# A change to a kernel

A Trainium2 kernel in raw Bass. Each change is traced through the code before it is run; then its result is given, and at the end why.

## The inputs

From the reference program:

~~~python
kernel_name = 'mk_adaln_d2_jaxref_r8_f9ac0c'
~~~

The reference program's inputs, by name, type and shape:

~~~text
L0_attn_J: float32 [4, 1024, 128]
L0_attn_W_Q: float32 [128, 128]
L0_attn_W_K: float32 [128, 128]
L0_attn_gamma: float32 [128]
L0_attn_beta: float32 [128]
L0_ffn_gate_w: float32 [8, 128]
L0_ffn_gate_b: float32 [8]
L0_ffn_w1: float32 [8, 128, 512]
L0_ffn_b1: float32 [8, 512]
L0_ffn_w2: float32 [8, 512, 128]
L0_ffn_b2: float32 [8, 128]
L0_c: float32 [4, 128]
L0_wmod: float32 [128, 768]
L1_attn_W_emb: float32 [2048, 128]
L1_attn_W_anchor: float32 [64, 64]
L1_attn_W_out: float32 [128, 1024]
L1_attn_b_out: float32 [128]
L1_ffn_w1_w: float32 [512, 128]
L1_ffn_w1_s: float32 [512]
L1_ffn_w2_w: float32 [512, 128]
L1_ffn_w2_s: float32 [512]
L1_ffn_h1_w: float32 [512, 512]
L1_ffn_h1_s: float32 [512]
L1_ffn_h2_w: float32 [512, 512]
L1_ffn_h2_s: float32 [512]
L1_ffn_w3_w: float32 [128, 512]
L1_ffn_w3_s: float32 [128]
L1_c: float32 [4, 128]
L1_wmod: float32 [128, 768]
~~~

## The kernel

This version passes the check below. Parts that the changes do not touch are left out, as marked.

~~~python
import itertools
from contextlib import ExitStack
import concourse.bass as bass
from concourse import mybir
ALU = mybir.AluOpType
ACT = mybir.ActivationFunctionType
F32 = mybir.dt.float32
F32R = mybir.dt.float32r
I32 = mybir.dt.int32
U32 = mybir.dt.uint32
X = mybir.AxisListType.X
B, N, D = 4, 1024, 128
T = N // 128
G, GT = 2, 4
GW = GT * 128
E, HC = 8, 4
H, DH, A = 16, 64, 64
AC = H * A // 128
# ... lines 19 to 24 left out
NT = WIDE + HALVES
# ... lines 26 to 33 left out
TINY = 2.938737e-39
# ... lines 35 to 44 left out
class Events:
    def __init__(self, sem, jobs, by=1):
        self.sem, self.jobs, self.by = sem, list(jobs), by
        self.at = {job: i for i, job in enumerate(self.jobs)}
        self.raised = 0
    def credit(self):
        return len(self.jobs) * self.by
    def now(self, job, b):
        return self.sem, ((b + 1) * len(self.jobs) + self.at[job] + 1) * self.by
    def before(self, job, b):
        return self.sem, (b * len(self.jobs) + self.at[job] + 1) * self.by
    def raise_(self, job):
        assert self.jobs[self.raised % len(self.jobs)] == job, (job, self.jobs[self.raised % len(self.jobs)])
        self.raised += 1
        return self.sem, self.by
class Spans(Events):
# ... lines 61 to 64 left out
    def now(self, s, b):
        return self.sem, sum(len(spans(i)) for i in range(b)) + s + 1
    def raise_(self, s):
        at = self.raised - len(spans(0))
        assert s == (at % G if at >= 0 else self.raised), (s, self.raised)
        self.raised += 1
        return self.sem, 1
class Once:
    def __init__(self, sem, jobs):
        self.sem, self.jobs = sem, list(jobs)
# ... lines 75 to 78 left out
    def raise_(self, job):
        assert self.jobs[self.raised] == job, (job, self.jobs[self.raised])
        self.raised += 1
        return self.sem, 1
def build(nc, ins, out):
    ctx = ExitStack()
    with ctx:
        def sb(name, shape, dt=F32):
            return ctx.enter_context(nc.sbuf_tensor(name, shape, dt))
        def sem(name):
            return ctx.enter_context(nc.semaphore(name))
# ... lines 90 to 96 left out
        anch = sb("anch", [128, 2, H * A], F32R)
# ... lines 98 to 101 left out
        ident = sb("ident", [128, 128])
# ... lines 103 to 105 left out
        ones = sb("ones", [128, 1])
# ... lines 107 to 150 left out
        sel = sb("sel", [128, T, E], F32R)
        tot = sb("tot", [128, E], F32R)
        tsum = sb("tsum", [128, E])
        gap = sb("gap", [128, T])
# ... lines 155 to 160 stand in the diff
        arena_at = nc.sbuf_base
        sb("arena", [128, 104 * 256])
        def at(name, kb, shape, dt=F32):
            return nc.alloc_sbuf_tensor_at(name, shape, dt, offset=arena_at + kb * 1024)
        hid = at("hid", 0, [128, 2, HC, 2, GW], F32R)
        hidc = at("hidc", 88, [128, 1, HC, 2, GW], F32R)
        attnT = at("attnT", 0, [128, AC, N])
        ring = at("ring", 32, [128, 4, GW])
# ... lines 169 to 175 left out
        a_raw = at("a_raw", 0, [128, H * A])
# ... lines 177 to 210 left out
        misc = at("misc", 60, [128, 2, GW])
        tmp = at("tmp", 64, [128, 2, GW])
        cmat = at("cmat", 68, [128, AC, 128])
        xb = at("xb", 72, [128, 2, T, 128])
        yb = at("yb", 80, [128, TOP_K, T, 128])
        ps = ctx.enter_context(nc.psum_tensor("ps", [128, 8, 512], F32))
# ... lines 217 to 220 left out
        gs2, ts, cs, bs, tiles_ = range(G), range(T), range(HC), range(B), range(NT)
        bgs = [(b, g) for b in bs for g in gs2]
# ... lines 223 to 273 left out
        out_stored = [[sem(f"out_stored{i}{g}") for g in gs2] for i in range(2)]
        gathered = [sem(f"gathered{s}") for s in spans(0)]
        pe_res = Events(sem("pe_res"), [("A", 0), ("h3T", 0), ("A", 1), ("h3T", 1), ("F", 0), ("F", 1)])
        pe_h2T = Spans(sem("pe_h2T"))
        pe_logits = Events(sem("pe_logits"), ts)
        pe_maxT = Events(sem("pe_maxT"), ts)
# ... lines 280 to 286 stand in the diff
            return [(g, part)] if part == "y" else [(g, part, c) for c in cs]
        ffn_order = [(0, "ab"), (0, "h1"), (1, "ab"), (0, "h2"), (1, "h1"), (0, "y"), (1, "h2"), (1, "y")]
        pe_ffn = Events(sem("pe_ffn"), [j for o in ffn_order for j in ffn_jobs(*o)])
        act_hi = Events(sem("act_hi"), [(g, c) for g in gs2 for c in cs])
        act_y0 = Spans(sem("act_y0"))
        act_hT = Spans(sem("act_hT"))
        act_maxT = Events(sem("act_maxT"), ts)
        act_exp = Events(sem("act_exp"), ts)
        act_attnT = Events(sem("act_attnT"), [(t, h) for t in ts for h in range(2)])
        act_zs = Events(sem("act_zs"), ["z"])
        act_y = Events(sem("act_y"), [("A", 0), ("A", 1), ("F", 0), ("F", 1)])
        act_h3T = Events(sem("act_h3T"), gs2)
        hidden_order = [o for o in ffn_order if o[1] != "y"]
        act_ffn = Events(sem("act_ffn"), [(g, p, c) for g, p in hidden_order for c in cs])
        var, norm, root = {}, {}, {}
        for k in ("L1a", "L1b"):
            for n, d in (("dve_var", var), ("dve_norm", norm), ("pool_rs", root)):
                ev = Events(sem(f"{n}_{k}"), gs2) if k == "L1b" else Spans(sem(f"{n}_{k}"))
# ... lines 305 to 307 left out
        dve_hT = Events(sem("dve_hT"), [("ffn", 0), ("ffn", 1)])
        dve_hTa = Spans(sem("dve_hTa"))
        dve_split = Events(sem("dve_split"), [(g, p, c) for g, p in hidden_order for c in cs])
        dve_res = Events(sem("dve_res"), [(p, g) for p in "AF" for g in gs2])
        dve_max = Events(sem("dve_max"), ts)
        dve_rec = Events(sem("dve_rec"), ts)
        dve_attn = Events(sem("dve_attn"), ts)
        dve_srec = Events(sem("dve_srec"), ["s"])
        dve_c = Events(sem("dve_c"), range(4))
# ... lines 317 to 323 stand in the diff
        REST_PARTS = [(fab, 0), (fh1, 0), (fh1, 1024), (fh2, 0), (fh2, 1024), (fy, 0)]
        HT_BANKS = (6, 7, 0, 0)
        def hT_place(s, b):
            n = 128 * len(span(s, b))
# ... lines 328 to 331 left out
        set_free = {(0, "ab"): (pe_fin, ("O", 1)), (0, "h1"): (pe_fin, ("O", 1)),
# ... lines 333 to 358 left out
        def _(sp):
# ... lines 360 to 439 left out
            for j in range(NT + 2):
# ... lines 441 to 451 left out
                if j == LATE_LOADS:
                    load(w_emb[:, :], ins["w_emb"], l_emb)
                    load(w_oa[0:64, 0, 0:A], ins["w_anchor"], l_emb)
                    load(w_oa[64:128, :, :], ins["w_out"], l_emb)
            for b in bs:
                for g in gs2:
                    sp.wait_ge(*dve_res.now(("F", g), b))
                    load(by_tile(out[b])[:, g * GT:(g + 1) * GT, :], xb[:, b % 2, g * GT:(g + 1) * GT, :],
                         out_stored[b % 2][g])
            for i in range(2):
                for g in gs2:
                    sp.wait_ge(out_stored[i][g], 16 * B // 2)
        @block.gpsimd
        def _(pool):
            gp = nc.gpsimd
            gp.memset(ident[:, :], 0.0).then_inc(u_pool, 1)
            gp.memset(ones[:, :], 1.0).then_inc(u_pool, 1)
            gp.memset(ones_f[:, :], 1.0).then_inc(u_pool, 1)
            gp.memset(neghalf[:, :], -0.5).then_inc(u_pool, 1)
            gp.memset(oh_f[:, :], 0.0).then_inc(u_pool, 1)
            pool.wait_ge(u_pool, 5)
            gp.affine_select(out=ident[:, :], in_=ident[:, :], compare_op=ALU.not_equal, fill=1.0, base=0,
                             pattern=[[-1, 128]], channel_multiplier=1).then_inc(u_pool, 1)
            gp.affine_select(out=tri_f[:, :], in_=ones_f[:, :], compare_op=ALU.is_gt, fill=0.0, base=0,
                             pattern=[[1, 128]], channel_multiplier=-1).then_inc(u_pool, 1)
            for base in (0, -H):
                v = oh_f[:, :].rearrange("p (h a) -> p h a", h=H)
                gp.affine_select(out=v, in_=v, compare_op=ALU.not_equal, fill=1.0 if base else -1.0, base=base,
                                 pattern=[[-1, H], [0, A]], channel_multiplier=1).then_inc(u_pool, 1)
                pool.wait_ge(u_pool, 8 if base == 0 else 9)
            gp.memset(zeros[:, :, :], 0.0).then_inc(u_pool, 1)
            def rstd(k, b):
                pool.wait_ge(*dve_var[k].done(b))
                gp.tensor_tensor(rs[k][:, b, :], ve[k][:, :], neghalf[:, :], ALU.pow)\
                    .then_inc(*pool_rs[k].raise_(b))
            def scatter(b, part):
                pool.wait_ge(*act_h1.done((b, 1)))
                pool.wait_ge(*dve_pos.done(b))
                for t in part:
                    for k in range(TOP_K):
                        gp.indirect_dma_start(disp, bass.IndirectOffsetOnAxis(pos[:, b, k, t:t + 1].bitcast(U32), 0),
# ... lines 493 to 502 left out
            settled(gp.tensor_scalar(w_[:, 0:2, :], mj[:, 2], 0.0, 2.0, ALU.is_ge, ALU.mult))
            settled(gp.tensor_scalar(w_[:, 0:2, :], w_[:, 0:2, :], -1.0, None, ALU.add))
            settled(gp.tensor_tensor(w_[:, 2:4, :], w_[:, 0:2, :], mj[:, 2], ALU.mult))
            settled(gp.tensor_scalar(w_[:, 2:4, :], w_[:, 2:4, :], 0.25, None, ALU.max))
            settled(gp.tensor_tensor(mj[:, 2], w_[:, 0:2, :], w_[:, 2:4, :], ALU.mult))
            pool.wait_ge(l_ln, 32)
            settled(gp.tensor_tensor(r_[:, R_GG, :], mod[0:B, 0, 2, :], gb_rows[0:B, 0, :], ALU.mult))
            gp.tensor_tensor(r_[:, R_GBETA, :], mod[0:B, 0, 2, :], gb_rows[0:B, 1, :], ALU.mult).then_inc(pool_rows, 1)
# ... lines 511 to 515 left out
            gp.tensor_tensor(xa[:, 1], xa[:, 1], over_tiles(R_GBETA, 1, T), ALU.add).then_inc(pool_beta, 1)
# ... lines 517 to 519 left out
            for i in range(2):
                gp.tensor_tensor(parts[0][:, :, i, 1, :], raw[0][:, i], f(parts[0][:, :, i, 0, :]), ALU.subtract)\
# ... lines 522 to 526 left out
            def gather(b, places):
                for t, k in places:
# ... lines 529 to 531 left out
                    gp.indirect_dma_start(yb[:, k, t, :], None, ydisp,
                                          bass.IndirectOffsetOnAxis(ypos[:, b, k, t:t + 1].bitcast(U32), 0))\
                        .then_inc(gathered[s], 16)
            def rstd1(k, g, b):
                t_ = span_at(g, b) if k == "L1a" else slice(g * GT, (g + 1) * GT)
                pool.wait_ge(*var[k].now(g, b))
                gp.tensor_tensor(rs[k][:, 0, t_], ve[k][:, t_], neghalf[:, t_], ALU.pow).then_inc(*root[k].raise_(g))
            def modulate(s, b):
                pool.wait_ge(*norm["L1a"].now(s, b))
                h, n = hn[:, span_at(s, b), :], len(span(s, b))
                gp.tensor_tensor(h, h, over_tiles(R_C1A1, b, n), ALU.mult).then_inc(*pool_mul.raise_(s))
                pool.wait_ge(*pool_mul.now(s, b))
                gp.tensor_tensor(h, h, over_tiles(R_SA1, b, n), ALU.add).then_inc(*pool_h.raise_(s))
# ... lines 545 to 551 left out
            gather(0, places[0:8])
            prepared(0, 0)
            gather(0, places[8:10])
            prepared(1, 0)
# ... lines 556 to 562 stand in the diff
                if more:
# ... lines 564 to 575 stand in the diff
                        modulate(3, 0)
                    if more and t < T - 3:
                        gather(b + 1, places[2 * t:2 * t + 2])
                if more:
                    gather(b + 1, places[2 * (T - 3):])
                if more:
                    for g in gs2:
                        rstd1("L1a", g, b + 1)
                for g in gs2:
                    rstd1("L1b", g, b)
                if more:
                    pool.wait_ge(*dve_split.now((1, "ab", HC - 1), b))
                    for g in gs2:
                        modulate(g, b + 1)
        @block.scalar
        def _(act):
            sc = nc.scalar
            def copy(dst, src, scale=1.0):
                return sc.activation(dst, src, ACT.Copy, scale=scale)
            turns = itertools.cycle(range(4))
            def load_table(func):
                i = next(turns)
                sc.activation(unused[:, i:i + 1], ones[:, :], func)
            def from_psum(bank, dst, ev, job, func=ACT.Copy, n=GW, **kw):
                sc.activation(dst, ps[:, bank, 0:n], func, **kw).then_inc(*ev.raise_(job))
            def expert_hi(q):
# ... lines 602 to 604 left out
                copy(parts[q % 2][:, :, :, :, :].rearrange("p e w s n -> p w e s n")[:, :, :, 0, :], raw[q % 2][:, :, :, :])\
                    .then_inc(*w_hi.raise_(q))
            def normalize(k, src, dst, b, ev):
                act.wait_ge(*dve_nmr[k].done(b))
                for t in ts if b else range(GT, T):
                    last = sc.activation(dst[:, t, :], src[:, t, :], ACT.Identity, scale=rs[k][:, b, t:t + 1],
# ... lines 611 to 631 left out
            def gram_out(b):
# ... lines 633 to 635 left out
                copy(gs[:, :], ps[:, 1, 0:128]).then_inc(*act_gs.raise_(b))
# ... lines 637 to 649 left out
            def tanh(b):
# ... lines 651 to 653 left out
                sc.activation(th[:, :], gap[:, :], ACT.Tanh, scale=0.5).then_inc(*act_th.raise_(b))
            def raw_out(l):
                act.wait_ge(*pe_setup.done(f"raw{l}"))
                for j in range(2):
                    last = copy(mod[0:B, l, 3 * j:3 * j + 3, :].rearrange("p j d -> p (j d)"), ps[0:B, 2 + 2 * l + j, 0:384])
                last.then_inc(*act_raw.raise_(l))
            act.wait_ge(l_mod, 32)
            sc.activation(silu[:, :], silu[:, :], ACT.Silu).then_inc(u_silu, 1)
            act.wait_ge(u_pool, 5)
            load_table(ACT.Tanh)
            def first_half(b):
                for g in gs2:
                    h0T_out(b, g)
                for g in gs2:
# ... lines 668 to 679 left out
            for b in bs:
                zb_made(b)
                for g in gs2:
                    h1T_out(b, g)
                for g in gs2:
# ... lines 685 to 693 left out
            for i, (w, at_, n) in enumerate(L1_PARTS):
                copy(w[:, 0, :], ffn_raw[:, at_:at_ + n]).then_inc(*f_hi.raise_(i))
# ... lines 696 to 701 left out
            def gelu(j, c):
# ... lines 703 to 706 left out
                if c in ACT_HI:
                    if j >= 2:
                        act.wait_ge(*mp_s.done(j - 2))
                    sc.activation(ring[:, c, 0:n], ps[:, 2 + c, 0:n], ACT.Gelu, bias=bias)
                    from_psum(2 + c, hid[:, j % 2, c, 0, 0:n], ma_gelu, (j, c), ACT.Gelu, n, bias=bias)
                else:
                    from_psum(2 + c, ring[:, c, 0:n], ma_gelu, (j, c), ACT.Gelu, n, bias=bias)
# ... lines 714 to 731 left out
            def gates_scaled(b, s):
                act.wait_ge(*all_gathered(s, b))
                for t in span(s, b):
                    last = sc.activation(yb[:, 0, t, :], yb[:, 0, t, :], ACT.Copy, scale=wgt[:, b, 0, t:t + 1])
                last.then_inc(*act_y0.raise_(s))
            def hT_attn(b, s):
                bank, g, tok = hT_place(s, b)
                act.wait_ge(*pe_h2T.now(s, b))
                act.wait_ge(*pe_logits.before(T - 1, b))
                from_psum(bank, hTa[:, 0, g, tok], act_hT, s, n=128 * len(span(s, b)))
            def attnT_out(t, b):
                if t == 0:
# ... lines 744 to 751 stand in the diff
                    if c == 0:
                        act.wait_ge(*set_free[g, part][0].now(set_free[g, part][1], b))
                    act.wait_ge(*dve_prod.now((g, c), b))
                    copy(dst[:, c, 0, :], ring[:, 2 * (c % 2) + 1, :]).then_inc(*act_hi.raise_((g, c)))
                for c in cs:
                    act.wait_ge(*pe_ffn.now((g, "a" if part == "ab" else part, c), b))
                    if part == "ab":
                        if c >= 2:
                            act.wait_ge(*dve_prod.now((g, c - 2), b))
                        else:
                            act.wait_ge(*(dve_split.now((0, "h1", 2 * c), b) if g else pe_fin.now(("C", 3), b)))
                        sc.activation(ring[:, 2 * (c % 2), :], ps[:, ffn_bank(g, "a", c), :], ACT.Silu,
# ... lines 764 to 768 left out
                    else:
# ... lines 770 to 772 left out
                        if c in ACT_HI:
                            if c == 0 and (g, part) in set_free:
                                act.wait_ge(*set_free[g, part][0].now(set_free[g, part][1], b))
                            sc.activation(ring[:, c, :], ps[:, ffn_bank(g, part, c), :], ACT.Gelu, scale=fs[:, s:s + 1])
                            sc.activation(dst[:, c, 0, :], ps[:, ffn_bank(g, part, c), :], ACT.Gelu, scale=fs[:, s:s + 1])\
                                .then_inc(*act_ffn.raise_((g, part, c)))
                        else:
                            sc.activation(ring[:, c, :], ps[:, ffn_bank(g, part, c), :], ACT.Gelu, scale=fs[:, s:s + 1])\
# ... lines 781 to 783 left out
            def out_y(g, b):
                act.wait_ge(*pe_ffn.now((g, "y"), b))
                from_psum(ffn_bank(g, "y"), tmp[:, g, :], act_y, ("F", g), ACT.Copy, scale=col(GBS3, b))
            act.wait_ge(u_emb, 1)
            copy(a_raw[:, :], ps[:, 2:4, :].rearrange("p a n -> p (a n)"), scale=DH ** -0.5).then_inc(u_anch, 1)
            act.wait_ge(u_anch, 1)
            copy(anch[:, 0, :], a_raw[:, :]).then_inc(u_anch_hi, 1)
            load_table(ACT.Exp)
            act.wait_ge(u_emb, 2)
            copy(vout[:, 0:1024], ps[:, 4:6, :].rearrange("p a n -> p (a n)")).then_inc(u_vout, 1)
# ... lines 794 to 796 left out
            def maxT_out(t, b):
# ... lines 798 to 800 left out
                copy(mTs[:, :], ps[:, 1, 0:128]).then_inc(*act_maxT.raise_(t))
            maxT_out(0, 0)
            for b in bs:
                more = b + 1 < B
                for t in range(T + 2):
                    if b == 0 and t in (3, 5):
                        hT_attn(0, 2 + t // 5)
                    if 0 < t < T:
                        maxT_out(t, b)
                    if b == 0 and t == 1:
# ... lines 811 to 817 stand in the diff
                        attnT_out(t - 2, b)
                    if t < T:
# ... lines 820 to 826 stand in the diff
                        k0 = 2 + 2 * (t % 2)
                        sc.activation(ring[:, e0:e0 + 2, :], ps[:, k0:k0 + 2, :], ACT.Exp)\
                            .then_inc(*act_exp.raise_(t))
                    if b == 0 and t == 0:
# ... lines 831 to 833 left out
                if more:
                    for g in gs2:
                        gates_scaled(b + 1, g)
                for g in gs2:
                    act.wait_ge(*pe_fin.now(("O", g), b))
                    if g == 0:
                        act.wait_ge(*pe_res.before(("F", 1), b))
                    from_psum(2 + g, tmp[:, g, :], act_y, ("A", g), ACT.Identity, scale=col(GA1, b), bias=col(GABO, b))
# ... lines 842 to 848 stand in the diff
                def modulated():
                    act.wait_ge(*pe_res.now(("h3T", 1), b))
                    from_psum(0, misc[:, 1, :], act_h3T, 1, ACT.Identity, scale=col(C1B1, b), bias=col(SB1, b))
                hidden(0, "h1", b, modulated)
# ... lines 853 to 868 left out
        def _(dve):
# ... lines 870 to 873 left out
            def settle(own, ins_):
                chain = chains[own]
                chain[1] += 1
                ins_.then_inc(chain[0], 1)
                dve.wait_ge(chain[0], chain[1])
# ... lines 879 to 939 left out
            def centred(b):
# ... lines 941 to 944 left out
                v.scalar_tensor_tensor(pm[:, b % 2, :], ps[:, 1, 128:256], D ** -0.5, ident[:, :], ALU.mult, ALU.add)\
                    .then_inc(*dve_pm.raise_(b))
                dve.wait_ge(*dve_pm.done(b))
                settle(own, v.tensor_reduce(pmean[:, :], pm[:, b % 2, :], X, ALU.add))
# ... lines 949 to 956 left out
            def inner_stats(b):
                for g in gs2:
# ... lines 959 to 1013 left out
            SIZE, START, SHIFT, WIDE_AT, HALF_AT, PAST = 0, 1, 2, 3, 4, 5
            wide, half = slice(0, E), slice(E, 2 * E)
            def plan_tiles():
# ... lines 1017 to 1062 left out
                v.tensor_reduce(b2sel[:, :], ended[:, :, 0:E], X, ALU.add).then_inc(dve_meta, 1)
            def y_positions():
# ... lines 1065 to 1067 left out
                begin, step, from_, halves = mseg[:, WIDE_AT, wide], mseg[:, WIDE_AT, half], mseg[:, HALF_AT, wide], mseg[:, HALF_AT, half]
# ... lines 1069 to 1195 left out
            def split_expert(j, c):
# ... lines 1197 to 1201 left out
                if c in ACT_HI:
                    v.tensor_tensor(lo, ring[:, c, 0:n], f(hi), ALU.subtract).then_inc(*md_split.raise_((j, c)))
# ... lines 1204 to 1255 left out
            def residual(p, g, bank, b):
                x_ = xb[:, b % 2, g * GT:(g + 1) * GT, :]
                dve.wait_ge(*pe_res.now((p, g), b))
                v.tensor_tensor(x_, x_, ps[:, bank, :].rearrange("p (t d) -> p t d", t=GT), ALU.add)\
                    .then_inc(*dve_res.raise_((p, g)))
                if p == "A":
                    dve.wait_ge(*dve_res.now((p, g), b))
# ... lines 1263 to 1268 left out
            def hT_ffn(g, b):
# ... lines 1270 to 1272 left out
                split(b, hT[:, 0, g, :], hT[:, 1, g, :], misc[:, g, :], dve_hT, ("ffn", g))
            def neg_max(t, b):
                dve.wait_ge(*pe_logits.now(t, b))
# ... lines 1276 to 1280 left out
                settle(b, v.tensor_reduce(minus, ps[:, k0:k0 + 2, :].rearrange("p k (h a) -> p (k h) a", a=A), X, ALU.max,
                                          negate=True))
                settle(b, v.tensor_reduce(rounded, minus.unsqueeze(2), X, ALU.max, negate=True))
                both_ = f(m32[:, i, 0:4 * H]).rearrange("p (k h) -> p h k", k=2)[:, 0:H, :]
                v.tensor_reduce(f(m32[:, i, H:2 * H]), both_, X, ALU.add).then_inc(*dve_max.raise_(t))
            def exponentials(t):
                return ring[:, 2 * (t % 2):2 * (t % 2) + 2, :].rearrange("p k (h a) -> p (k h) a", a=A)
            def sums(t, b):
                dve.wait_ge(*act_exp.now(t, b))
                settle(b, v.tensor_reduce(lsum[:, :], exponentials(t), X, ALU.add))
                v.reciprocal(lrec[:, :], lsum[:, :]).then_inc(*dve_rec.raise_(t))
            def scaled(t, b):
                dve.wait_ge(*dve_rec.now(t, b))
                e = exponentials(t)
                to = e if t else misc[:, :, :].rearrange("p k (h a) -> p (k h) a", a=A)
                v.tensor_tensor(to, e, lrec[:, :].unsqueeze(2).broadcast_to([128, H, A]), ALU.mult)\
                    .then_inc(*dve_attn.raise_(t))
            def hidden(g, part, b, midway=None):
# ... lines 1299 to 1302 left out
                def remainder(c, slot):
                    v.tensor_tensor(dst[:, c, 1, :], ring[:, slot, :], f(dst[:, c, 0, :]), ALU.subtract)\
# ... lines 1305 to 1308 left out
                for c in cs:
                    dve.wait_ge(*act_ffn.now((g, part, c), b))
                    if part == "ab":
# ... lines 1312 to 1314 left out
                        elif g:
                            dve.wait_ge(*dve_split.now((0, "h1", 2 * c + 1), b))
                        slot = 2 * (c % 2) + 1
                        v.scalar_tensor_tensor(ring[:, slot, :], ps[:, ffn_bank(g, "b", c), :],
                                               fs[:, HC + c:HC + c + 1], ring[:, slot - 1, :], ALU.mult, ALU.mult)\
# ... lines 1320 to 1324 left out
                    else:
                        if c in ACT_HI:
                            remainder(c, c)
                        else:
                            split(b, dst[:, c, 0, :], dst[:, c, 1, :], ring[:, c, :], dve_split, (g, part, c))
# ... lines 1330 to 1332 left out
            v.tensor_reduce(rest[:, 0:1], rest[:, :], X, ALU.max).then_inc(*dve_setup.raise_("rest"))
            dve.wait_ge(*pe_setup.done("rest"))
            settle("rows", v.tensor_reduce(flag[:, :], ps[0:1, 0, 0:128], X, ALU.max))
# ... lines 1336 to 1351 left out
            for b in bs:
# ... lines 1353 to 1371 left out
                for t in range(4, T + 1):
                    if t < T:
                        neg_max(t, b)
                    if b == 0 and t == 4:
                        normalized("L1a", 3, 0)
                    if b == 0 and t == 5:
# ... lines 1378 to 1387 stand in the diff
                    dve.wait_ge(*pe_fin.now(("C", j), b))
                    src = ps[:, 2 + j, :].rearrange("p (k n) -> p k n", k=2)
                    for half in range(2):
                        p = slice(64 * half, 64 * half + 64)
                        last = v.tensor_tensor(cmat[p, 2 * j:2 * j + 2, :], src[p, :, half * 128:half * 128 + 128],
                                               srec[p, 2, 2 * j:2 * j + 2].unsqueeze(2).broadcast_to([64, 2, 128]),
                                               ALU.mult)
                    last.then_inc(*dve_c.raise_(j))
                if more:
                    for g in gs2:
                        combine(b + 1, g)
                residual("A", 0, 1, b)
# ... lines 1400 to 1405 left out
                residual("A", 1, 1, b)
# ... lines 1407 to 1424 left out
        def _(pe):
            te = nc.tensor
            def transposes(bank, srcs):
                for i, s in enumerate(srcs):
                    last_ = te.transpose(ps[:, bank, i * 128:(i + 1) * 128], s, ident[:, :])
                return last_
            def three(out_, w, x, first, last_, all_=True):
                te.matmul(out_, w(0), x(0), start=first, stop=False)
                if not all_:
                    return te.matmul(out_, w(0), x(1), start=False, stop=last_)
                te.matmul(out_, w(0), x(1), start=False, stop=False)
                return te.matmul(out_, w(1), x(0), start=False, stop=last_)
            def tiles(x, g):
                return [x[:, t, :] for t in range(g * GT, (g + 1) * GT)]
            def quarters(x):
                return [x[:, t * 128:(t + 1) * 128] for t in range(GT)]
# ... lines 1441 to 1445 left out
            def h0_back(b, g):
                pe.wait_ge(*act_h0T.done((b, g)))
                transposes(half_bank(g), quarters(h0T[:, b % 2, g, :])).then_inc(*pe_h0.raise_((b, g)))
            def gram(b):
                if b:
                    pe.wait_ge(*dve_pm.done(b - 1))
                for g in gs2:
                    pe.wait_ge(*act_h0.done((b, g)))
                    for t in range(g * GT, (g + 1) * GT):
                        last = te.matmul(ps[:, 1, 0:128], h0[:, t, :], h0[:, t, :], start=t == 0, stop=t == T - 1)
                last.then_inc(*pe_gram.raise_(b))
            def product(b):
                pe.wait_ge(*act_gs.done(b))
                te.matmul(ps[:, 1, 128:256], wwt[:, :], gs[:, :], start=True, stop=True).then_inc(*pe_P.raise_(b))
            def first_half(b):
                for g in gs2:
                    z_transposed(b, g)
                for g in gs2:
# ... lines 1464 to 1466 left out
            def rows_times(b, bank, mat, g, ev):
                for t in range(g * GT, (g + 1) * GT):
                    last = te.matmul(ps[:, bank + g, (t % GT) * 128:(t % GT + 1) * 128],
                                     h0T[:, b % 2, g, (t % GT) * 128:(t % GT + 1) * 128], mat, start=True, stop=True)
                last.then_inc(*ev.raise_((b, g)))
            def jn_raw(b):
# ... lines 1473 to 1475 left out
                for g in gs2:
                    rows_times(b, 2, pm[:, b % 2, :], g, pe_raw)
            def jn_centred(b, halves=gs2):
                pe.wait_ge(*dve_pcat.done(b))
                for g in halves:
# ... lines 1481 to 1487 left out
            def h1_back(b, g):
                pe.wait_ge(*act_h1T.done((b, g)))
                transposes(half_bank(g), quarters(h1T[:, b % 2, g, :])).then_inc(*pe_h1.raise_((b, g)))
            def gates(b):
                if b:
                    pe.wait_ge(*dve_rank.done(b - 1))
                for t in ts:
                    if t % GT == 0:
                        pe.wait_ge(*act_h1T.done((b, t // GT)))
                    last = te.matmul(ps[:, 6, t * E:(t + 1) * E],
# ... lines 1498 to 1515 left out
            for j, at_ in enumerate((1, 0)):
                last = te.matmul(ps[:, 1, j * B:(j + 1) * B], wm[:, 0, at_ * 128:(at_ + 1) * 128], silu[:, 0:4],
                                 start=True, stop=True)
            last.then_inc(*pe_setup.raise_("cols0"))
            for l in range(2):
                if l:
                    pe.wait_ge(l_mod1, 16)
                for j in range(2):
                    last = te.matmul(ps[0:B, 2 + 2 * l + j, 0:384], silu[:, 4 * l:4 * l + 4],
# ... lines 1525 to 1527 left out
            te.matmul(ps[:, 6, 0:128], wkq[:, 0, :], wkq[:, 1, :], start=True, stop=True).then_inc(*pe_setup.raise_("ww"))
            pe.wait_ge(u_pool, 7)
            for g in gs2:
                z_transposed(0, g)
            for g in gs2:
# ... lines 1533 to 1536 left out
            te.matmul(ps[:, 6, 0:256], ident[0:B, 0:1].broadcast_to([B, 128]),
# ... lines 1538 to 1542 left out
            for g in gs2:
                z_transposed(1, g)
            pe.wait_ge(*dve_setup.done("rows"))
            for j, (l, at_) in enumerate([(0, 4), (0, 3), (1, 2), (1, 4), (1, 3), (1, 5)]):
                te.transpose(ps[:, 6, j * B:(j + 1) * B], mod[0:B, l, at_, :], ident[0:B, 0:B])
            pe.wait_ge(*dve_setup.done("consts"))
            te.matmul(ps[:, 6, 128:256], ones_r[:, :], ltri[:, :], start=True, stop=True).then_inc(*pe_setup.raise_("cols"))
            for g in gs2:
# ... lines 1551 to 1554 left out
            for g in gs2:
# ... lines 1556 to 1559 left out
            for b in bs:
                if b:
                    if b + 1 < B:
                        jn_raw(b + 1)
                    for g in gs2:
# ... lines 1565 to 1568 left out
                for g in gs2:
# ... lines 1570 to 1573 left out
                if b + 2 < B:
                    for g in gs2:
                        z_transposed(b + 2, g)
                    for g in gs2:
# ... lines 1578 to 1582 left out
            te.matmul(ps[:, 6, COUNTS], ones_r[:, :], tot[:, :], start=True, stop=True).then_inc(pe_cnt, 1)
# ... lines 1584 to 1597 left out
            def second_product(j):
# ... lines 1599 to 1602 left out
                for c in cs:
                    pe.wait_ge(*md_split.done((j, c)))
                    last_ = three(ps[:, 6 + j % 2, 0:n], lambda i: wbuf[:, j % 3, 1, i, c * 128:(c + 1) * 128],
                                  lambda i: hid[:, j % 2, c, i, 0:n], c == 0, c == HC - 1)
                last_.then_inc(*mp_s.raise_(j))
            def y_transposed(j):
# ... lines 1609 to 1611 left out
                transposes(1, quarters(yT[:, j % 2, :])[0:width(j) // 128]).then_inc(*mp_y.raise_(j))
# ... lines 1613 to 1622 left out
            def h2_transposed(s, b):
                pe.wait_ge(*pool_h.now(s, b))
                if b:
                    pe.wait_ge(*(dve_res.now(("A", 1), b - 1) if s else act_h3T.now(1, b - 1)))
                elif s >= 2:
                    pe.wait_ge(*act_attnT.now((2 * s - 4, 0), b))
                transposes(hT_place(s, b)[0], [hn[:, t, :] for t in span(s, b)]).then_inc(*pe_h2T.raise_(s))
            def logits(t, b):
                pe.wait_ge(*dve_hTa.now(t // len(span(0, b)), b))
                pe.wait_ge(*(act_exp.now(t - 2, b) if t >= 2 else act_ffn.before((1, "h2", 2 * t + 1), b)))
                tok = slice((t % GT) * 128, (t % GT + 1) * 128)
                for h in range(2):
                    last_ = three(ps[:, 2 + 2 * (t % 2) + h, :], lambda i: hTa[:, i, t // GT, tok],
                                  lambda i: anch[:, i, h * 512:(h + 1) * 512], True, True)
                last_.then_inc(*pe_logits.raise_(t))
            def max_transposed(t, b):
                pe.wait_ge(*dve_max.now(t, b))
                if b and t == 0:
                    pe.wait_ge(*dve_hTa.now(1, b))
                if t >= 3:
                    pe.wait_ge(*act_attnT.now((t - 3, 1), b))
                transposes(1, [f(m32[:, t % 2, :])]).then_inc(*pe_maxT.raise_(t))
            def shift(t, b):
                pe.wait_ge(*act_maxT.now(t, b))
                for h in range(2):
                    last_ = te.matmul(ps[:, 2 + 2 * (t % 2) + h, :], mTs[:, :], onehot[:, h * 512:(h + 1) * 512],
                                      start=False, stop=True, skip_group_check=True)
                last_.then_inc(*pe_shift.raise_(t))
            def attention(t, h):
                return ring[:, 2 * (t % 2) + h, :] if t else misc[:, h, :]
            def gather(t, b):
                pe.wait_ge(*dve_attn.now(t, b))
                if t == 0:
                    pe.wait_ge(*(dve_res.before(("F", 1), b) if b else dve_hTa.now(1, b)))
                for h in range(2):
                    last_ = te.matmul(ps[:, 6 + h, :], hn[:, t, :], attention(t, h),
                                      start=t == 0, stop=t == T - 1)
                last_.then_inc(*pe_z.raise_(t))
            def attn_transposed(t, b):
                for h in range(2):
                    if t:
# ... lines 1664 to 1672 stand in the diff
                        pe.wait_ge(*dve_c.now(k // 2, b))
                    last_ = te.matmul(ps[:, 2 + g, :], cmat[:, k, :], attnT[:, k, g * GW:(g + 1) * GW],
                                      start=k == 0, stop=k == AC - 1)
                if AC - 1 in ks:
                    last_.then_inc(*pe_fin.raise_(("O", g)))
            def residual_transposed(p, g, bank, b):
                pe.wait_ge(*act_y.now((p, g), b))
                if p == "A":
                    pe.wait_ge(*(dve_res.now(("A", 0), b) if g else dve_srec.now("s", b)))
                transposes(bank, quarters(tmp[:, g, :])).then_inc(*pe_res.raise_((p, g)))
            def h3_transposed(g, b):
                pe.wait_ge(*norm["L1b"].now(g, b))
                if g:
                    pe.wait_ge(*act_h3T.now(0, b))
                transposes(0, quarters(misc[:, g, :])).then_inc(*pe_res.raise_(("h3T", g)))
            def bank_read(job, b):
                i = ffn_outs.index(job)
                if i < FFN_BANKS:
                    return act_y.now(("A", 1), b)
# ... lines 1692 to 1703 left out
            def hidden_layer(g, part, w, src, b, all_, midway=None):
                x = hset(sets[g, src])
                for pair in range(2):
                    if pair and midway:
                        midway()
                    for kc in cs:
                        pe.wait_ge(*dve_split.now((g, src, kc), b))
                        for o in (2 * pair, 2 * pair + 1):
# ... lines 1712 to 1714 left out
                            last_ = three(ps[:, ffn_bank(g, part, o), :], lambda i: w[:, i, at_:at_ + 128],
                                          lambda i: x[:, kc, i, :], kc == 0, kc == HC - 1, all_)
                            if kc == HC - 1:
                                last_.then_inc(*pe_ffn.raise_((g, part, o)))
            def last_layer(g, b, all_, midway=None):
                x = hset(sets[g, "h2"])
                pe.wait_ge(*bank_read((g, "y"), b))
                for kc in cs:
# ... lines 1723 to 1725 left out
                    last_ = three(ps[:, ffn_bank(g, "y"), :], lambda i: fy[:, i, kc * 128:(kc + 1) * 128],
                                  lambda i: x[:, kc, i, :], kc == 0, kc == HC - 1, all_)
                last_.then_inc(*pe_ffn.raise_((g, "y")))
            def ffn(b, more, all_):
# ... lines 1730 to 1741 left out
                if more:
                    logits(0, b + 1)
                    logits(1, b + 1)
# ... lines 1745 to 1750 left out
            te.transpose(ps[0:1, 0, 0:128], rest[:, 0:1], ident[:, :]).then_inc(*pe_setup.raise_("rest"))
# ... lines 1752 to 1754 left out
            for h in range(H):
                last = te.matmul(ps[:, 2 + h // 8, (h % 8) * A:(h % 8 + 1) * A],
                                 w_emb[0:64, h * 128:(h + 1) * 128], w_oa[0:64, 0, 0:A], start=True, stop=True)
            last.then_inc(u_emb, 1)
            for h in range(H):
                last = te.matmul(ps[:, 4 + h // 4, (h % 4) * 128:(h % 4 + 1) * 128],
# ... lines 1761 to 1769 left out
            def second_layer(all_):
                h2_transposed(0, 0)
                logits(0, 0)
                logits(1, 0)
# ... lines 1774 to 1776 left out
                for b in bs:
                    more = b + 1 < B
                    for t in range(T + 2):
                        if b == 0 and t in (3, 5):
                            h2_transposed(2 + t // 5, 0)
                        if t >= 2:
                            gather(t - 2, b)
                        if 0 < t < T:
                            max_transposed(t, b)
                        if t == 1 and b:
                            residual_transposed("F", 1, ffn_bank(1, "y"), b - 1)
                        if t >= 2:
                            attn_transposed(t - 2, b)
                        if 2 <= t + 1 < T:
# ... lines 1791 to 1806 stand in the diff
                                             vout[:, q * 256:(q + 1) * 256], start=True, stop=True)
                        last.then_inc(*pe_fin.raise_(("C", j)))
                    pe.wait_ge(*act_attnT.now((T - 1, 1), b))
                    outputs(0, range(AC), b)
                    outputs(1, range(1), b)
                    residual_transposed("A", 0, 1, b)
                    outputs(1, range(1, 7), b)
                    h3_transposed(0, b)
                    outputs(1, range(7, AC), b)
                    residual_transposed("A", 1, 1, b)
# ... lines 1817 to 1863 left out
~~~

## The check

Each version is built for the chip and then run in the instruction-level simulator with its race detector on. The run must end, and the outputs must be finite and agree with the reference within bounds. A version can fail by a data race, a semaphore race, a deadlock, NaN or inf, wrong values, a read of memory that it has not written, or a refusal by the build. The simulator fills memory that was never written with NaN and refuses most reads of bytes that still belong to an earlier tile.

## Change 1, to the kernel above

~~~diff
--- before.py
+++ after.py
@@ -155,6 +155,8 @@
         newton = sb("newton", [128, 2, T])
         th = sb("th", [128, T])
         m32 = sb("m32", [128, 2, 128], F32R)
+        part_sums = sb("part_sums", [128, AC, T])
+        colsum = sb("colsum", [128, AC])
         lsum = sb("lsum", [128, H])
         lrec = sb("lrec", [128, H])
         srec = sb("srec", [128, 3, AC])
@@ -280,7 +282,7 @@
         pe_shift = Events(sem("pe_shift"), ts)
         pe_z = Events(sem("pe_z"), ts)
         pe_attnT = Events(sem("pe_attnT"), [(t, h) for t in ts for h in range(2)])
-        pe_fin = Events(sem("pe_fin"), ["s"] + [("C", j) for j in range(4)] + [("O", g) for g in gs2])
+        pe_fin = Events(sem("pe_fin"), [("C", j) for j in range(4)] + [("O", g) for g in gs2])
         def ffn_jobs(g, part):
             if part == "ab":
                 return [(g, k, c) for c in cs for k in "ab"]
@@ -317,7 +319,6 @@
         dve_prod = Events(sem("dve_prod"), [(g, c) for g in gs2 for c in cs])
         pool_mul = Spans(sem("pool_mul"))
         pool_h = Spans(sem("pool_h"))
-        pool_asum = Events(sem("pool_asum"), range(1, T))
         every = [v for v in list(locals().values()) if isinstance(v, Events)]
         every = [v for i, v in enumerate(every) if v not in every[:i] and v not in ln_events] + ln_events
         u_rest = sem("rest_made")
@@ -556,7 +557,6 @@
             gather(0, places[10:14])
             for b in bs:
                 more = b + 1 < B
-                asum = misc[:, :, :].rearrange("p a n -> p (a n)")
                 if b == 0:
                     gather(0, places[14:16])
                     prepared(2, 0)
@@ -564,12 +564,6 @@
                     gather(b + 1, places[0:2])
                 for t in range(1, T):
                     pool.wait_ge(*dve_attn.now(t, b))
-                    if t == 1:
-                        pool.wait_ge(*pe_attnT.now((0, 1), b))
-                    else:
-                        pool.wait_ge(*pool_asum.now(t - 1, b))
-                    gp.tensor_tensor(asum, asum, ring[:, 2 * (t % 2):2 * (t % 2) + 2, :]
-                                     .rearrange("p a n -> p (a n)"), ALU.add).then_inc(*pool_asum.raise_(t))
                     if b == 0 and t == 1:
                         rstd1("L1a", 3, 0)
                     if b == 0 and t == 2:
@@ -744,8 +738,10 @@
                     act.wait_ge(*pe_ffn.before((1, "y"), b))
                 for h in range(2):
                     act.wait_ge(*pe_attnT.now((t, h), b))
-                    copy(attnT[:, 4 * h:4 * h + 4, t * 128:(t + 1) * 128],
-                         ps[:, h, :].rearrange("p (k n) -> p k n", k=4)).then_inc(*act_attnT.raise_((t, h)))
+                    for k in range(4):
+                        last = sc.activation(attnT[:, 4 * h + k, t * 128:(t + 1) * 128], ps[:, h, k * 128:(k + 1) * 128],
+                                             ACT.Copy, accum_out=part_sums[:, 4 * h + k, t:t + 1])
+                    last.then_inc(*act_attnT.raise_((t, h)))
             def hidden(g, part, b, midway=None):
                 dst = hset(sets[g, part])
                 def rounded_product(c):
@@ -811,7 +807,6 @@
                         gates_scaled(0, 2)
                     if t == T + 1:
                         act.wait_ge(*pe_z.now(T - 1, b))
-                        act.wait_ge(*pool_asum.now(T - 2, b))
                         act.wait_ge(*pe_attnT.now((T - 2, 1), b))
                         copy(ring[:, 0:2, :], ps[:, 6:8, :]).then_inc(*act_zs.raise_("z"))
                     if t >= 2:
@@ -820,7 +815,6 @@
                         act.wait_ge(*pe_shift.now(t, b))
                         if t >= 2:
                             act.wait_ge(*pe_attnT.now((t - 2, 1), b))
-                            act.wait_ge(*(pool_asum.now(t - 2, b) if t > 2 else dve_attn.now(0, b)))
                         else:
                             act.wait_ge(*dve_split.before((1, "h2", HC - 1), b))
                         e0 = 2 * (t % 2)
@@ -842,7 +836,7 @@
                     if g == 0:
                         load_table(ACT.Silu)
                         act.wait_ge(*pe_res.now(("h3T", 0), b))
-                        act.wait_ge(*pe_fin.now("s", b))
+                        act.wait_ge(*pe_attnT.now((0, 1), b))
                         from_psum(0, misc[:, 0, :], act_h3T, 0, ACT.Identity, scale=col(C1B1, b), bias=col(SB1, b))
                 hidden(0, "ab", b)
                 load_table(ACT.Gelu)
@@ -1378,10 +1372,10 @@
                         hT_attn(3, 0)
                     sums(t - 1, b)
                     scaled(t - 1, b)
-                dve.wait_ge(*pe_fin.now("s", b))
-                v.tensor_scalar(srec[:, 0, :], ps[:, 5, 0:AC], TINY, None, ALU.is_ge)
-                v.tensor_scalar(srec[:, 1, :], ps[:, 5, 0:AC], TINY, None, ALU.max).then_inc(*dve_srec.raise_("s"))
-                dve.wait_ge(*dve_srec.now("s", b))
+                dve.wait_ge(*act_attnT.now((T - 1, 1), b))
+                settle(b, v.tensor_reduce(colsum[:, :], part_sums[:, :, :], X, ALU.add))
+                v.tensor_scalar(srec[:, 0, :], colsum[:, :], TINY, None, ALU.is_ge)
+                settle(b, v.tensor_scalar(srec[:, 1, :], colsum[:, :], TINY, None, ALU.max))
                 settle(b, v.reciprocal(srec[:, 2, :], srec[:, 1, :]))
                 settle(b, v.tensor_tensor(srec[:, 2, :], srec[:, 2, :], srec[:, 0, :], ALU.mult))
                 for j in range(4):
@@ -1664,9 +1658,12 @@
                         pe.wait_ge(*act_attnT.now((t - 1, h), b))
                     if b == 0 and h == 0 and t in (1, 3):
                         pe.wait_ge(*dve_hTa.now(2 + t // 3, b))
-                    if h == 1 and t + 2 < T:
-                        pe.wait_ge(*act_maxT.now(t + 2, b))
-                    transposes(h, quarters(attention(t, h))).then_inc(*pe_attnT.raise_((t, h)))
+                    last_first = h == 1 and t + 2 < T
+                    for i in (1, 2, 3, 0) if last_first else range(4):
+                        if last_first and i == 0:
+                            pe.wait_ge(*act_maxT.now(t + 2, b))
+                        last_ = te.transpose(ps[:, h, i * 128:(i + 1) * 128], quarters(attention(t, h))[i], ident[:, :])
+                    last_.then_inc(*pe_attnT.raise_((t, h)))
             def outputs(g, ks, b):
                 for k in ks:
                     if g == 0 and k % 2 == 0:
@@ -1791,16 +1788,9 @@
                             logits(t + 1, b)
                         if 0 < t < T:
                             shift(t, b)
-                    pe.wait_ge(*pool_asum.now(T - 1, b))
-                    asum = misc[:, :, :].rearrange("p a n -> p (a n)")
-                    for k in range(AC):
-                        last = te.matmul(ps[:, 5, k:k + 1], asum[:, k * 128:(k + 1) * 128], ones[:, :], start=True, stop=True)
-                    last.then_inc(*pe_fin.raise_("s"))
                     pe.wait_ge(*act_zs.now("z", b))
                     zT = ring[:, 0:2, :].rearrange("p a n -> p (a n)")
                     for j in range(4):
-                        if j == 3:
-                            pe.wait_ge(*dve_srec.now("s", b))
                         for k in range(2):
                             q = 2 * j + k
                             last = te.matmul(ps[:, 2 + j, k * 256:(k + 1) * 256], zT[:, q * 128:(q + 1) * 128],
~~~

### Trace

1. The hunks in order.
 - SBUF: adds `part_sums` [128, 8, 8] and `colsum` [128, 8], 288 bytes per partition.
 - `pe_fin` loses job "s", leaving C0..C3, O0, O1.
 - `pool_asum` is deleted.
 - Pool: the `asum` view of `misc` and the accumulating adds go.
 - ACT `attnT_out`: one copy per half becomes four `ACT.Copy` activations with `accum_out` into `part_sums[:, 4h+k, t]`, reading banks 0 and 1.
 - ACT: the `pool_asum` waits before the `act_zs` copy and before `exp` go, along with the `dve_attn.now(0, b)` alternative.
 - ACT: the write of `misc[:, 0, :]` now waits for `pe_attnT` (0, 1).
 - DVE: `srec` comes from `colsum` instead of bank 5, and the `dve_srec` raise goes.
 - PE `attn_transposed`: for h = 1 and t + 2 < T the quarters run 1, 2, 3, 0, and only quarter 0 waits for `act_maxT`.
 - PE: the eight bank 5 matmuls, their `pool_asum` wait, the "s" raise and the `dve_srec` wait before j = 3 go.

2. Does the new `pe_fin` count agree with its raises? The printed raises per batch are ("C", j) for j = 0..3, then ("O", 0) and ("O", 1). The new list has the same six jobs in that order. For b = 0, `now` gives 6 + 0 + 1 = 7 for C0 and 12 for O1. The printed users name only C and O. This closes on the list and the two `raise_` lines.

3. Are the new ACT operands legal and written before use? The source is `ps[:, h, k*128:(k+1)*128]`, fp32 PSUM, and the outputs are SBUF fp32. The Trainium skill's ScalarE page gives the instruction an accumulator output that sums fp32 results along the free dimension. For one half, k = 0..3 writes rows 4h..4h+3 at column t. Over h = 0, 1 and t = 0..7 every one of the 64 columns is written. DVE waits for `act_attnT.now((T - 1, 1), b)`, whose increment sits on the last of these activations on a FIFO engine. `colsum` is reduced under `settle` before its two readers. The first write of `srec[:, 0, :]` precedes the settled `max`, so the later product has intervening completed DVE work. No unwritten byte appears.

4. Can batch b + 1 overwrite `part_sums` while DVE reduces batch b? The reduce precedes `dve_c`, which the output matmuls wait for. ACT waits for `pe_fin` O before its `act_y` work and reaches the next `attnT_out` after it. The chain is DVE, PE, ACT, and `outputs` closes it.

5. Do the removed Pool waits uncover the ring or `misc`? At t = 2, `exp` writes ring slots 0 and 1, which `scaled(0)` reads. It still waits for `pe_attnT` (0, 1). PE issued that after `gather(0)`, which waits for `dve_attn` 0. At t = 4 the wait is `pe_attnT` (2, 1), which covers both PE readers and `scaled(2)`. At t = 9 the copy to slots 0 and 1 waits for `pe_attnT` (6, 1). The `misc[:, 0, :]` overwrite waits for `pe_attnT` (0, 1) and `h3T` 0, and the Pool reader no longer exists. These reuses close.

6. Does bank 5 need the wait removed before j = 3? Its DVE reader of "s" is gone. Its last other reader is `exp(7)`, before `act_zs` on ACT's FIFO, and PE waits for `act_zs`. That closes it.

7. What of bank 1 in the new transpose order? At t = 2, `max_transposed(2)` writes bank 1 columns 0..127 and ACT copies them in `maxT_out`. PE runs the four bank 0 transposes, then bank 1 quarters 1, 2, 3 without waiting for that copy. The bytes differ: 128..511 against 0..127. Quarter 0 waits for `act_maxT` 2, so no byte is contended. The bank is shared, however, and the Trainium skill's PSUM page says a TensorE write and a ScalarE read in one bank and quadrant collide if they coincide, even at disjoint columns. Nothing orders them here. Four transposes stand between the producer and quarter 1, so overlap in time depends on the schedule. This is a real hazard whose firing is possible rather than certain.

8. Who now raises `dve_srec`? The declaration `dve_srec = Events(sem("dve_srec"), ["s"])` stays. The only printed raise was on the removed line `.then_inc(*dve_srec.raise_("s"))`. Its replacement is `settle(b, v.tensor_scalar(srec[:, 1, :], colsum[:, :], TINY, None, ALU.max))`, which increments a chain semaphore instead. The following `reciprocal`, product and `dve_c` lines do not raise it either.

9. Does any wait on it remain? The diff removes two, the DVE one and the one before j = 3. `residual_transposed` lies outside every hunk and keeps `pe.wait_ge(*(dve_res.now(("A", 0), b) if g else dve_srec.now("s", b)))`. The call `residual_transposed("A", 0, 1, b)` takes g = 0, so this wait executes. For b = 0 it asks for ((0 + 1) * 1 + 0 + 1) * 1 = 2.

10. Could the starting credit meet it? `credit()` is `len(self.jobs) * self.by` = 1, and the lines that apply it are left out. The value therefore reaches at most 1 against 2. Left-out DVE lines sit around the residuals, but a second raise there would have shifted the passing code's counts for `"s"`, which has one job per batch.

11. What happens then? PE has run `outputs(0, range(AC), 0)` and `outputs(1, range(1), 0)` and stops at the wait. `pe_res` ("A", 0) is never raised, so DVE stops in `residual("A", 0, 1, 0)`. ACT stops at the `h3T` wait and SP at `dve_res` F. No printed engine can release PE.

12. Ranking. The bank 1 overlap of step 7 comes earlier in the program, from t = 2, but needs an unfavourable meeting of two accesses to disjoint bytes. The orphaned wait of steps 8 to 11 is met on every schedule in the first batch. The forecast is a hang on `dve_srec`, with a bank conflict at bank 1 as the lesser alternative.

Verdict before the run: it deadlocks (chance of passing: 3 in 100).

### Result

The version failed with a data race.

~~~text
PsumBankConflict: PSUM bank conflict (core 0): Activation READ(ps) and the earlier PE WRITE(ps) both use PSUM bank 1, partitions 0-31, and nothing orders them: the earlier instruction is PE instruction #1091 and engine Activation is only synchronized with PE instructions through #1084.
Prior Instruction I-7555 :  PE Matmult out=[dt.float32@ps_set+896:[[4096, 128], [1, 128]]] in=[dt.float32@ident_set:[[128, 128], [1, 128]], dt.float32@misc_97_set+896:[[1024, 128], [1, 128]]] start_tensor_calc=True stop_tensor_calc=True is_transpose=True tile_size=(128, 128) tile_position=(0, 0) 
Current Instruction I-2282 : ACT Activation wait:S[pe_shift]>=10 out=[dt.float32r@mTs_set:[[128, 128], [1, 128]]] in=[dt.float32@ps_set+512:[[4096, 128], [1, 128]], 0, 1, 0] func=ActivationFunctionType.Copy  update:S[act_maxT]++1
~~~

## Trying a fix

Step 7 found this fault: PE #1091 writes `ps` +896, quarter 3 of bank 1, while ACT's `mTs` copy reads from +512, synchronized only through PE #1084. The `act_maxT` wait must precede quarter 1. The orphaned `dve_srec` of steps 8 to 11 also needs its raise.

~~~diff
--- before.py
+++ after.py
@@ -1376,5 +1376,6 @@
                 settle(b, v.tensor_reduce(colsum[:, :], part_sums[:, :, :], X, ALU.add))
                 v.tensor_scalar(srec[:, 0, :], colsum[:, :], TINY, None, ALU.is_ge)
-                settle(b, v.tensor_scalar(srec[:, 1, :], colsum[:, :], TINY, None, ALU.max))
+                v.tensor_scalar(srec[:, 1, :], colsum[:, :], TINY, None, ALU.max).then_inc(*dve_srec.raise_("s"))
+                dve.wait_ge(*dve_srec.now("s", b))
                 settle(b, v.reciprocal(srec[:, 2, :], srec[:, 1, :]))
                 settle(b, v.tensor_tensor(srec[:, 2, :], srec[:, 2, :], srec[:, 0, :], ALU.mult))
@@ -1661,5 +1662,5 @@
                     last_first = h == 1 and t + 2 < T
                     for i in (1, 2, 3, 0) if last_first else range(4):
-                        if last_first and i == 0:
+                        if last_first and i == 1:
                             pe.wait_ge(*act_maxT.now(t + 2, b))
                         last_ = te.transpose(ps[:, h, i * 128:(i + 1) * 128], quarters(attention(t, h))[i], ident[:, :])
~~~

Quarter 1 comes first in the order 1, 2, 3, 0, so every bank 1 transpose now follows ACT's copy. One `dve_srec` raise per batch brings the count to 2 in batch 0, which `residual_transposed` asks for, and still holds `reciprocal` back. No new wait cycle appears, since `dve_srec` needs only `act_attnT`. What remains is a fault in the `accum_out` sums or in left-out readers; that risk looks small. Chance of passing: 87 in 100.

The patched version passed the check.

The run bears out that the `act_maxT` wait belongs ahead of quarter 1. The `dve_srec` hunk was not tested alone, and the patched version was not run on a chip. The patch cures the conflict and gives up the overlap of quarters 1 to 3 with ACT's copy, so the order 1, 2, 3, 0 no longer gains anything. By the printed lines, deleting the `dve_srec` wait in `residual_transposed` would also mend the orphan, since `outputs(0, range(AC), b)` already waits for `dve_c`, raised later.

## Why change 1 failed

The rule, from the message and the Trainium skill's PSUM page, is that engines must be ordered per bank and quadrant; different columns do not help.

Before the change, `pe.wait_ge(*act_maxT.now(t + 2, b))` stood ahead of all four bank 1 transposes of a half, so ACT's copy out of that bank had finished before the first of them.

On a chip the page gives `PSUM_COLLISION`, status 1004 and mostly wrong data for colliding readers, when the two accesses coincide; whether this schedule makes them coincide is not run.

The trace in hindsight. Step 7 found the exact pair, then weakened it: "This is a real hazard whose firing is possible rather than certain." It assumed the check needs the two accesses to meet in time. The check as stated runs a race detector, and the message says "nothing orders them", so an absent order is enough. Step 12 then ranked the hang first.

The printed loop shows the sequence: `attn_transposed(t - 2, b)` runs at trip 2, while `residual_transposed("A", 0, 1, b)` follows the whole loop. The bank conflict is reached first.

Steps 8 to 11 on `dve_srec` agree with the printed lines, but no run reached the hang by itself. The patched version restores the raise and keeps the wait.

To carry over. When a change moves a wait behind some of an engine's accesses to a PSUM bank, check the accesses now ahead of it against the other engine's access to that bank and quadrant, whatever the columns. An unordered pair met earlier in the program outranks a later certain hang when a race detector is on.
